# A change to a kernel

A Trainium2 kernel in raw Bass. Each change is traced through the code before it is run; then its result is given, and at the end why.

## The inputs

The reference program's inputs, by name, type and shape:

~~~text
L0_attn_x: float32 [8, 512, 128]
L0_attn_proj_mat: float32 [8, 128]
L0_attn_Wq: float32 [128, 128]
L0_attn_bq: float32 [128]
L0_attn_Wk: float32 [128, 128]
L0_attn_bk: float32 [128]
L0_attn_Wv: float32 [128, 128]
L0_attn_bv: float32 [128]
L0_attn_Wo: float32 [128, 128]
L0_attn_bo: float32 [128]
L0_ffn_W1: float32 [8, 128, 512]
L0_ffn_b1: float32 [8, 512]
L0_ffn_W2: float32 [8, 512, 128]
L0_ffn_b2: float32 [8, 128]
L0_ffn_Wr: float32 [128, 8]
L0_ffn_br: float32 [8]
~~~

## The kernel

This version passes the check below. Parts that the changes do not touch are left out, as marked.

~~~python
import math
from contextlib import ExitStack
import concourse.bass as bass
from concourse import mybir
F32 = mybir.dt.float32
U32 = mybir.dt.uint32
BF16 = mybir.dt.bfloat16
F16 = mybir.dt.float16
ALU = mybir.AluOpType
ACT = mybir.ActivationFunctionType
AX = mybir.AxisListType
P = 128
BATCH, LEN = 8, 512
LT = LEN // P
TILES = BATCH * LT
HEADS, DH = 16, 8
HG = 4
G = HEADS // HG
PADH = P // G
FEAT = 128
SPL = 3
PADW = PADH + DH
STK = SPL * SPL * DH
EXP, HID, HT = 8, 512, 4
UC = 1024
UNITS = 2 * HG * G * LEN // UC
# ... lines 27 to 33 stand in the diff
MAGIC = 12582912.0
# ... lines 35 to 37 left out
MAGIC_LAST = 0.5 - 1.0 / 256
TOPK = 2
ROWS = BATCH * LEN
REGION = ROWS + P
XW = P + 3
N_TILES = 72
UNROLL = 8
RING_X = UNROLL
QUAD = UNROLL // 2
AHEAD = 2
# ... lines 48 to 55 stand in the diff
    return sum((x in POOL_SQ) == pool for x in range(u))
def build(nc, x, proj, Wq, bq, Wk, bk, Wv, bv, Wo, bo, W1, b1, W2, b2, Wr, br,
          c_ident, c_negi, c_mask, c_iota, c_base, c_tile, c_tri, c_tok, c_pad, out):
    parts_dram = nc.dram_tensor("parts_dram", [BATCH, 2, SPL, P, LEN], BF16).ap()
    routed_dram = nc.dram_tensor("routed_dram", [(EXP + 1) * REGION, XW], F32).ap()
# ... lines 61 to 64 left out
    with ctx:
        def sb(name, shape, dt=F32):
            return ctx.enter_context(nc.sbuf_tensor(name, shape, dt))
        def sem(name):
            return ctx.enter_context(nc.semaphore(name))
        ident = sb("ident", [P, P])
# ... lines 71 to 76 left out
        wo_perm = sb("wo_perm", [P, P])
# ... lines 78 to 84 left out
        bo_bc = sb("bo_bc", [P, P])
# ... lines 86 to 92 stand in the diff
        base = sb("base", [P, EXP])
        base_0 = sb("base_0", [P, EXP])
# ... lines 95 to 100 stand in the diff
        xr_T = sb("xr_T", [P, LEN])
# ... lines 102 to 108 left out
        slot_k = sb("slot_k", [P, TOPK, LT, EXP])
# ... lines 110 to 116 stand in the diff
        warm = sb("warm", [P, LT])
        x_all = sb("x_all", [P, TILES, P])
        x_in = sb("x_in", [P, LT, P])
# ... lines 120 to 127 stand in the diff
        kvT = sb("kvT", [P, 2, FEAT])
# ... lines 129 to 134 left out
        mv = sb("mv", [P, LT, 2])
# ... lines 136 to 163 stand in the diff
        rstd_f = take(BATCH * LT).rearrange("p (r t) -> p r t", r=BATCH)
        shift_f = take(BATCH * LT).rearrange("p (r t) -> p r t", r=BATCH)
        ang = ctx.enter_context(nc.psum_tensor("ang", [P, 3, UC], F32))
        misc = ctx.enter_context(nc.psum_tensor("misc", [P, 2, 512], F32))
        banks = [ang[:, i // 2, (i % 2) * 512:(i % 2) * 512 + 512] for i in range(6)] + \
# ... lines 169 to 175 stand in the diff
            "angles", "rounded", "reduced", "sines", "sq_v", "sq_p",
            "xT_mm", "xT_ev", "q_mm", "q_ev", "k_mm", "k_ev", "v_mm", "v_ev", "split", "parts_out",
            "kvT_mm", "kvT_ev", "kv_mm", "kv_ev", "c_mm", "c_ev", "out_mm", "out_ev", "wo_mm",
# ... lines 179 to 192 stand in the diff
        block = ctx.enter_context(nc.Block())
        def wait(eng, name, per, b, off):
            sm = s[name] if isinstance(name, str) else name
            if isinstance(b, int):
                if per * b + off > 0:
                    eng.wait_ge(sm, per * b + off)
            else:
                eng.wait_ge(sm, b * per + off)
        def hold(eng, name, per, b, off):
            wait(eng, name, per, b, off)
            if not isinstance(b, int):
                eng.sem_inc(s["held"], 1)
        def back(i, r, n):
            return (i, r - n) if r >= n else (i - 1, r - n + UNROLL)
        def dense(pads):
            return pads.rearrange("p n (a w) -> p n a w", a=HG)[:, :, :, 0:DH]
        tile8 = [P, LT, EXP]
        def over(v, shape):
            return v.broadcast_to(shape)
# ... lines 212 to 227 left out
            eng.tensor_tensor(f, f, p[:, 0, :], ALU.subtract).then_inc(s["split"], 1)
            hold(eng, "split", 6, b, n + 1)
            eng.tensor_copy(p[:, 1, :], f).then_inc(s["split"], 1)
            wait(eng, "split", 6, b, n + 2)
            eng.tensor_tensor(p[:, 2, :], f, p[:, 1, :], ALU.subtract).then_inc(s["split"], 1)
# ... lines 233 to 238 left out
        def _(sp):
# ... lines 240 to 275 left out
            for dst, src in ((iota[:, :], c_iota.partition_broadcast(P)), (base[:, :], c_base.partition_broadcast(P)),
                             (base_0[:, :], c_base.partition_broadcast(P)), (tile_no[:, :], c_tile.partition_broadcast(P)),
                             (tri[:, :], c_tri), (pad_rows[:, :], c_pad)):
                sp.dma_start(dst, src).then_inc(s["wload"], 16)
# ... lines 280 to 307 stand in the diff
                    hold(sp, "y_at_ok", TOPK, i, r // QUAD + 1 - TOPK)
                    hold(sp, "xb_ok", UNROLL, i, r + 1 - RING_X)
                sp.dma_start(xg[:, r, :], routed_dram[bass.ds(row, P), :]).then_inc(x_in_sem[r], 16)
# ... lines 311 to 316 stand in the diff
            for r in range(UNROLL):
                sp.wait_ge(y_sem[r], 16 * N_TILES // UNROLL)
# ... lines 319 to 327 left out
        def _(pe):
# ... lines 329 to 352 left out
            for i in (1, 2):
                mm = pe.transpose(raw_bank[1][:, (i - 1) * P:i * P], w_raw[:, i, :], ident[:, :])
# ... lines 355 to 357 left out
            pe.wait_ge(s["negi_in"], 16)
# ... lines 359 to 365 stand in the diff
                    pe.wait_ge(s["raw_ev"], 2)
# ... lines 367 to 397 left out
            def reduce_turns(b, ph, u):
                wait(pe, "rounded", UNITS, b, u + 1)
                for t in range(2):
                    mm = pe.matmul(ang[:, slot(ph, u), t * 512:(t + 1) * 512], negi[:, :],
                                   turns[:, u % 2, t * 512:(t + 1) * 512], start=False, stop=True,
                                   skip_group_check=True)
                mm.then_inc(s["reduced"], 1)
# ... lines 405 to 451 left out
            def wo_product(b):
                wait(pe, "out_ev", 1, b, 1)
                for t in range(LT):
                    mm = pe.matmul(misc[:, 1, t * P:(t + 1) * P], outT[:, t * P:(t + 1) * P], woT[:, :],
                                   start=True, stop=True)
                mm.then_inc(s["wo_mm"], 1)
            def rows_T(b, *free):
                wait(pe, "xn_ok", 1, b, 1)
                wait(pe, *free)
                for t in range(LT):
                    mm = pe.transpose(misc[:, 1, t * P:(t + 1) * P], rows_s[:, t, 0:P], ident[:, :])
                mm.then_inc(s["xr_mm"], 1)
            def logits(b, *free):
                wait(pe, "xr_ev", 1, b, 1)
                wait(pe, *free)
                for t in range(LT):
                    mm = pe.matmul(misc[:, 1, t * EXP:(t + 1) * EXP], xr_T[:, t * P:(t + 1) * P], wr_s[:, :],
                                   start=True, stop=True)
                mm.then_inc(s["lg_mm"], 1)
            def ranks(b, *free):
                wait(pe, "picked", 1, b, 1)
                wait(pe, *free)
                o = misc[:, 1, :]
                n = LT * EXP
                pe.matmul(o[:, 0:n], tri[:, :], picks[:, :], start=True, stop=False, skip_group_check=True)
                for t in range(1, LT):
                    pe.matmul(o[:, t * EXP:n], ones_b[:, :], picks[:, 0:n - t * EXP],
                              start=False, stop=False, skip_group_check=True)
                for t in range(LT):
# ... lines 481 to 486 stand in the diff
                for u in range(UNITS):
# ... lines 488 to 493 stand in the diff
                        x_T(b + 1, *(("q_ev", 1, b, 1) if first else ("v_ev", 1, b, 1)))
# ... lines 495 to 498 left out
                    if u == 2 and not first:
                        out_product(b - 1, 3, 0)
# ... lines 501 to 516 stand in the diff
                        kv_turn(b)
# ... lines 518 to 532 left out
            first_heads(2)
# ... lines 534 to 576 stand in the diff
                mm.then_inc(s["h_t"], 1)
            def second_layer(i, r):
                wait(pe, "h_e", UNROLL, i, r + 1)
                wait(pe, "y_e", UNROLL, i, r - 1)
                for j in range(HT):
                    mm = pe.matmul(y_bank[r % 2][:, 0:P], hidT[:, r % 2, j * P:(j + 1) * P],
                                   w_now[:, r % W_RING, AT_W2 + j * P:AT_W2 + (j + 1) * P],
                                   start=(j == 0), stop=(j == HT - 1))
# ... lines 585 to 599 stand in the diff
            def out_evac(b):
                wait(act, "out_mm", HG, b, HG)
                wait(act, "c_ev", 1, b, 1)
                wait(act, "wo_mm", 1, b, 0)
                act.activation(outT[:, :], misc[:, 1, :], ACT.Identity, bias=c_sum[:, :]).then_inc(s["out_ev"], 1)
# ... lines 605 to 612 left out
            def sines(b, ph, u):
# ... lines 614 to 621 left out
                act.activation(f[:, 1, :], a, ACT.Sin, scale=TWO_PI / 2).then_inc(s["sines"], 1)
# ... lines 623 to 628 stand in the diff
                for t in range(LT):
                    ins = act.activation(rows_s[:, t, 0:P], y[:, t, :], ACT.Identity,
                                         bias=shift[:, t:t + 1], scale=rstd[:, t:t + 1])
                ins.then_inc(s["xn_ok"], 1)
            act.dma_start(ident[:, :], c_ident).then_inc(s["k_in"], 16)
            act.dma_start(x_in[:, :, :], x_rows[0]).then_inc(s["xin_in"], 16)
            for dst, src in ((bqk[0:1, :], bk.unsqueeze(0)), (bqk[1:2, :], bq.unsqueeze(0))):
# ... lines 636 to 641 stand in the diff
            proj_evac(0, 0, 1)
            proj_evac(0, 1, 0)
            act.wait_ge(s["sel_mm"], 1)
            for half in range(2):
                at = slice(half * LEN // 2, (half + 1) * LEN // 2)
                act.activation(stk[:, 0, 0, :, at], sel_out[0:STK, :, at], ACT.Copy).then_inc(s["sel_ev"], 1)
            def body(b, ph):
# ... lines 649 to 654 stand in the diff
                        normalize(b - 1)
                    if u in (6, 7) and not last:
                        proj_evac(b + 1, u - 6, 1)
                    if u == 8 and not first:
# ... lines 659 to 681 stand in the diff
                               experts[:, bass.ds(x_e, 1), :].rearrange("p a n -> p (a n)"), ACT.Copy)\
                    .then_inc(s["w_ok"], 1)
            def gates(i, q):
                at = slice(q * QUAD, (q + 1) * QUAD)
                wait(act, "gap_ok", TOPK, i, q + 1)
                wait(act, "y_e", UNROLL, i, (q - 1) * QUAD)
                act.activation(gate[:, at, :], gap[:, at, :], ACT.Sigmoid, scale=2.0).then_inc(s["gate_ok"], 1)
                wait(act, "gate_ok", TOPK, i, q + 1)
            def scale_input(i, r):
                if r % QUAD == 0:
                    gates(i, r // QUAD)
                wait(act, "xb_ok", UNROLL, i, r + 1)
                x_b = xb[:, r % W_RING, :]
# ... lines 695 to 702 stand in the diff
                        scale_input(*back(i, r, 1))
# ... lines 704 to 713 left out
        def _(dve):
            dve.memset(zero_t[:, :], 0.0).then_inc(s["consts"], 1)
            dve.memset(minus_2[:, :], -2.0)
            dve.memset(minus_half[:, :], -0.5)
# ... lines 718 to 723 stand in the diff
            def permuted(w, bank, col):
# ... lines 725 to 739 left out
            dve.tensor_scalar(bqk_t[:, :], raw_bank[0][:, P:P + 2], TURN, None, ALU.mult).then_inc(s["raw_ev"], 1)
# ... lines 741 to 819 left out
                                  over(br_bc[:, :].unsqueeze(1), tile8), ALU.add).then_inc(s["lg_ok"], 1)
# ... lines 821 to 844 left out
            def residual(b):
                wait(dve, "wo_mm", 1, b, 1)
                dve.wait_ge(s["bo_ok"], BATCH)
                dve.wait_ge(s["wload"], 16 * N_WLOADS)
                xb = x_all[:, b * LT:(b + 1) * LT, :] if isinstance(b, int) else x_all[:, bass.ds(b * LT, LT), :]
                dve.tensor_tensor(y[:, :, :], misc[:, 1, :].rearrange("p (t d) -> p t d", t=LT), xb, ALU.add)\
# ... lines 851 to 857 stand in the diff
            def body(b, ph):
                first = isinstance(b, int) and b == 0
                last = isinstance(b, int) and b == BATCH - 1
                for u in range(UNITS):
# ... lines 862 to 867 stand in the diff
                    for step, piece in (() if first else AFTER_ROUND):
# ... lines 869 to 873 left out
                        square(b, u - 2)
# ... lines 875 to 880 stand in the diff
                        late_setup()
# ... lines 882 to 892 left out
            sequences(body)
# ... lines 894 to 936 stand in the diff
                dve.tensor_copy(xgT[:, r % 2, :], xT_bank[r % 2][:, 0:P]).then_inc(s["xT_e"], 1)
            def relu(i, r):
                wait(dve, "h_t", UNROLL, i, r + 1)
# ... lines 940 to 966 left out
            def output(i, r):
                wait(dve, "y_t", UNROLL, i, r + 1)
                wait(dve, "xbg_ok", UNROLL, i, r + 1)
                wait(dve, y_sem[r], 16, i, 0)
# ... lines 971 to 982 stand in the diff
                        if r == AHEAD:
# ... lines 984 to 1003 left out
        def _(pool):
# ... lines 1005 to 1012 left out
            def rsqrt(per, n, base):
                wait(pool, "ln_aggr", per, n, base + 1)
                pool.tensor_tensor(rstd[:, :], mv[:, :, 1], eps_t[:, :], ALU.add).then_inc(s["ln_eps"], 1)
                wait(pool, "ln_eps", per, n, base + 1)
                pool.tensor_tensor(shift[:, :], zero_t[:, :], mv[:, :, 0], ALU.subtract)
                pool.tensor_tensor(rstd[:, :], rstd[:, :], half_t[:, :], ALU.pow).then_inc(s["ln_pow"], 1)
                wait(pool, "ln_pow", per, n, base + 1)
                pool.tensor_tensor(shift[:, :], shift[:, :], rstd[:, :], ALU.mult).then_inc(s["ln_shift"], 1)
# ... lines 1021 to 1055 left out
            def slots_of_picks(b):
                wait(pool, "slot_ok", 1, b, 1)
# ... lines 1058 to 1077 stand in the diff
                wait(pool, "y_e", UNROLL, i, r + 1 - W_RING)
                pool.tensor_tensor(xb[:, r % W_RING, :], xg[:, r % RING_X, 0:P], w_now[:, r % W_RING, AT_B2:AT_B1],
# ... lines 1080 to 1086 stand in the diff
                        hold(pool, "y_e", UNROLL, j, q + 1)
# ... lines 1088 to 1134 left out
~~~

## The check

Each version is built for the chip and then run in the instruction-level simulator with its race detector on. The run must end, and the outputs must be finite and agree with the reference within bounds. A version can fail by a data race, a semaphore race, a deadlock, NaN or inf, wrong values, a read of memory that it has not written, or a refusal by the build. The simulator fills memory that was never written with NaN and refuses most reads of bytes that still belong to an earlier tile.

## Change 1, to the kernel above

~~~diff
--- before.py
+++ after.py
@@ -27,7 +27,7 @@
 HALF = UNITS // 2
 RING = 3
 KV_STEP = [4, 5, 6, 7, 8, 9, 10, 11]
-N_WLOADS = 14
+N_WLOADS = 12
 N_SETUP = 8
 POOL_SQ = (1, 3, 4, 6, 8, 10, 12)
 TURN = 1.0 / (2.0 * math.pi * math.sqrt(DH))
@@ -48,8 +48,11 @@
 SEND_LAG = 3
 AT_W2, AT_B2, AT_B1 = HID, 2 * HID, 2 * HID + P
 WROW = AT_B1 + HT
-EARLY = HG * G * LEN // 2 // WROW
 W_RING = 4
+EARLY_TILES = 40
+EARLY_BATCHES = 6
+BIAS_E = EXP // 2
+ADDS_ON_DVE = 24
 def slot(phase, u):
     return (UNITS * phase + u) % RING
 def before(u, pool):
@@ -86,7 +89,6 @@
         pr = sb("pr", [STK, 3, FEAT])
         prb = sb("prb", [STK, 3, FEAT], BF16)
         proj_stk = sb("proj_stk", [STK, FEAT], BF16)
-        sel = sb("sel", [P, SPL, G, STK], BF16)
         wr_s = sb("wr_s", [P, EXP])
         br_bc = sb("br_bc", [P, EXP])
         iota = sb("iota", [P, EXP])
@@ -95,6 +97,7 @@
         tile_no = sb("tile_no", [P, N_TILES])
         tri = sb("tri", [P, P], F16)
         ones_b = sb("ones_b", [P, P], F16)
+        part_32 = sb("part_32", [P, 1])
         pad_rows = sb("pad_rows", [P, XW])
         rows_s = sb("rows_s", [P, LT, XW])
         ends_u = sb("ends_u", [P, EXP], U32)
@@ -110,7 +113,6 @@
         slots = sb("slots", [P, TOPK, LT], U32)
         b1_raw = sb("b1_raw", [EXP * HT, P])
         b1_s = sb("b1_s", [P, EXP * HT])
-        b2_s = sb("b2_s", [EXP, P])
         eps_t = sb("eps_t", [P, LT])
         half_t = sb("half_t", [P, LT])
         zero_t = sb("zero_t", [P, LT])
@@ -120,8 +122,10 @@
         xT = sb("xT", [P, LEN])
         qk_f = sb("qk_f", [P, 2, LEN])
         parts = sb("parts", [P, 2, SPL, LEN], BF16)
-        weights_mem = sb("weights_mem", [P, EXP * WROW])
-        stk = weights_mem[0:STK, 0:HG * G * LEN].bitcast(BF16).rearrange("p (s a g n) -> p s a g n", s=2, a=HG, g=G)
+        stk = sb("stk", [STK, 2, HG, G, LEN], BF16)
+        experts = sb("experts", [P, EXP, WROW])
+        n_sel = SPL * G * STK
+        sel = experts[:, 0, 0:n_sel // 2].bitcast(BF16).rearrange("p (i g r) -> p i g r", i=SPL, g=G)
         v_pad = sb("v_pad", [P, LT, G, HG * PADW])
         turns = sb("turns", [P, 2, UC], F16)
         feats = sb("feats", [P, HALF, 2, UC])
@@ -136,28 +140,35 @@
         rstd = sb("rstd", [P, LT])
         shift = sb("shift", [P, LT])
         fflat = feats[:, :, :, :].rearrange("p a b c -> p (a b c)")
-        experts = weights_mem[:, :].rearrange("p (e n) -> p e n", e=EXP)
         free_at = [0]
         def take(n):
             free_at[0] += n
             return fflat[:, free_at[0] - n:free_at[0]]
+        fflat_early = HALF // 2 * 2 * UC
         w_now = take(W_RING * WROW).rearrange("p (r n) -> p r n", r=W_RING)
         xg = take(RING_X * XW).rearrange("p (r n) -> p r n", r=RING_X)
         xb = take(W_RING * P).rearrange("p (r n) -> p r n", r=W_RING)
         xgT = take(2 * P).rearrange("p (r n) -> p r n", r=2)
         hidT = take(2 * HID).rearrange("p (r n) -> p r n", r=2)
-        y_row = take(UNROLL * P).rearrange("p (r n) -> p r n", r=UNROLL)
         first_pick = take(UNROLL).rearrange("p (r n) -> p r n", r=UNROLL)
         spare = take(UNROLL).rearrange("p (r n) -> p r n", r=UNROLL)
         gap = take(UNROLL).rearrange("p (r n) -> p r n", r=UNROLL)
         gate = take(UNROLL).rearrange("p (r n) -> p r n", r=UNROLL)
         y_at = take(UNROLL).rearrange("p (r n) -> p r n", r=UNROLL).bitcast(U32)
-        ended = take(N_TILES * EXP).rearrange("p (i e) -> p i e", i=N_TILES)
+        assert free_at[0] <= fflat_early
+        y_row = take(UNROLL * P).rearrange("p (r n) -> p r n", r=UNROLL)
         assert free_at[0] >= BATCH * TOPK * LEN
-        tiles_f = take(4 * EXP).rearrange("p (k e) -> p k e", k=4)
-        tab_f = take(6 * N_TILES).rearrange("p (k i) -> p k i", k=6)
-        tab_row = take(N_TILES).bitcast(U32)
-        tab_e = take(N_TILES).bitcast(U32)
+        tflat = qk_f[:, :, :].rearrange("p s n -> p (s n)")
+        table_at = [0]
+        def cut(n):
+            table_at[0] += n
+            return tflat[:, table_at[0] - n:table_at[0]]
+        ended = cut(EARLY_TILES * EXP).rearrange("p (i e) -> p i e", i=EARLY_TILES)
+        tiles_f = cut(8 * EXP).rearrange("p (k e) -> p k e", k=8)
+        e_f, start_f, row_f = (cut(EARLY_TILES) for _ in range(3))
+        e_w, spare_f = (cut(N_TILES) for _ in range(2))
+        tab_row, tab_e = (cut(N_TILES).bitcast(U32) for _ in range(2))
+        bias_part = (xT[:, :], x_in[:, :, :].rearrange("p t d -> p (t d)"))
         y_back = fflat[:, 0:BATCH * TOPK * LEN].rearrange("p (r k t d) -> p r k t d", r=BATCH, k=TOPK, t=LT)
         stats_f = take(BATCH * LT * 6).rearrange("p (r t n) -> p r t n", r=BATCH, t=LT)
         mv_f = take(BATCH * LT * 2).rearrange("p (r t n) -> p r t n", r=BATCH, t=LT)
@@ -169,7 +180,7 @@
                 [misc[:, i, :] for i in range(2)]
         raw_bank = banks[4:6]
         sel_out = ang[:, 1:3, :].rearrange("p s (g n) -> p (s g) n", n=LEN)
-        xT_bank, h_bank, y_bank = banks[0:2], banks[2:4], banks[6:8]
+        xT_bank, h_bank, y_bank = banks[0:2], banks[2:4], banks[4:6]
         s = {n: sem(n) for n in (
             "k_in", "qv_in", "bias_in", "proj_in", "negi_in", "late_in", "wload", "xload", "xin_in", "v_zero", "consts",
             "raw_T", "raw_ev", "pad_ok", "setup", "sel_0", "sel_ok", "sel_mm", "sel_ev",
@@ -179,14 +190,13 @@
             "y_ok", "bo_ok", "ln_stat", "ln_aggr", "ln_eps", "ln_pow", "ln_shift", "xn_ok", "xr_mm", "xr_ev",
             "lg_mm", "lg_ok", "top_ok", "idx_ok", "no_ok", "off_ok", "hot_ok", "picked", "meta", "rk_mm", "slot_ok", "based",
             "slotk_ok", "slots_ok", "scattered", "pads_at", "pads_in", "rt", "tab_ok",
-            "w1_in", "b1_mm", "b1_ok", "b2_mm", "b2_ok", "gap_ok", "gate_ok", "xbg_ok",
+            "w1_in", "w2_in", "b1_in", "b2_in", "b1_mm", "b1_ok", "bp_mm", "bp_ev", "b2_mm", "b2_ok", "gap_ok", "gate_ok", "xbg_ok",
             "xT_t", "xT_e", "h_t", "h_e", "y_t", "y_e", "w_ok", "xb_ok", "pick1", "pick2", "y_at_ok",
             "sum2", "fin_stat", "fin_aggr", "fin_eps", "fin_rstd", "fin_shift", "stored",
             "fin_ok",
             "held",
         )}
         stk_in = [[sem(f"stk_in{side}{g}") for g in range(HG)] for side in range(2)]
-        w2_in = [sem(f"w2_in{part}") for part in range(2)]
         x_in_sem = [sem(f"x_tile_in{r}") for r in range(RING_X)]
         y_sem = [sem(f"y_sent{r}") for r in range(UNROLL)]
         y_in_sem = [sem(f"y_in{r}") for r in range(BATCH)]
@@ -280,28 +290,29 @@
             own = c_tok.rearrange("(q t) s c -> s q t c", t=LT)
             for q in range(LT):
                 sp.dma_start(rows_s[q * P // LT:(q + 1) * P // LT, :, P:P + 2], own[q]).then_inc(s["wload"], 16)
-            sp.dma_start(b1_raw[:, :], b1.rearrange("e (j p) -> (e j) p", p=P)).then_inc(s["wload"], 16)
-            sp.dma_start(b2_s[:, :], b2).then_inc(s["wload"], 16)
+            def load_second(lo, hi):
+                for x_e in range(lo, hi):
+                    sp.dma_start(experts[:, x_e, AT_W2:AT_B2].rearrange("p (j d) -> p j d", j=HT),
+                                 W2[x_e].rearrange("(j p) d -> p j d", p=P)).then_inc(s["w2_in"], 16)
+            def load_first(lo, hi):
+                sp.dma_start(experts[:, lo:hi, 0:HID], W1[lo:hi].rearrange("e d h -> d e h")).then_inc(s["w1_in"], 16)
             for b in range(1, BATCH - 1):
                 load_x(b + 1)
                 stack(b)
+                if b == 1:
+                    load_second(0, BIAS_E)
+                    sp.dma_start(experts[:, :, AT_B2:AT_B1], b2.unsqueeze(0).broadcast_to([P, EXP, P]))\
+                        .then_inc(s["b2_in"], 16)
+                if b == 2:
+                    load_second(BIAS_E, EXP)
+                if b in (3, 4):
+                    load_first((b - 3) * BIAS_E, (b - 2) * BIAS_E)
             stack(BATCH - 1)
             sp.dma_start(routed_dram[EXP * REGION:EXP * REGION + P, :], pad_rows[:, :]).then_inc(s["pads_in"], 16)
-            for part, (lo, hi) in enumerate(((0, EARLY), (EARLY, EXP))):
-                sp.wait_ge(s["angles"], UNITS * (BATCH - 1) + HALF * (part + 1))
-                for x_e in range(lo, hi):
-                    sp.dma_start(experts[:, x_e, AT_W2:AT_B2].rearrange("p (j d) -> p j d", j=HT),
-                                 W2[x_e].rearrange("(j p) d -> p j d", p=P)).then_inc(w2_in[part], 16)
-                sp.dma_start(experts[:, lo:hi, 0:HID], W1[lo:hi].rearrange("e d h -> d e h")).then_inc(s["w1_in"], 16)
-            sp.wait_ge(s["pads_at"], 1)
-            ends = nc.values_load_multi_w_load_instructions(
-                ends_u[0:1, :], engines=[mybir.EngineType.SP], min_val=0, max_val=EXP * REGION - P)[1]
-            for end in ends:
-                sp.dma_start(routed_dram[bass.ds(end, P), :], pad_rows[:, :]).then_inc(s["pads_in"], 16)
             sp.wait_ge(s["tab_ok"], 2)
             rows = entries(mybir.EngineType.SP, tab_row, 0, (EXP + 1) * REGION - P)
-            sp.wait_ge(s["scattered"], 16 * TOPK * TILES)
-            sp.wait_ge(s["pads_in"], 16 * (EXP + 1))
+            sp.wait_ge(s["scattered"], 16 * TOPK * LT * EARLY_BATCHES)
+            sp.wait_ge(s["out_mm"], HG * (BATCH - 1) + HG // 2)
             def load_tile(i, r, row):
                 if i:
                     hold(sp, "xT_t", UNROLL, i, r + 1 - RING_X)
@@ -311,6 +322,15 @@
             for r in range(UNROLL):
                 load_tile(0, r, rows[r])
             for i in range(1, N_TILES // UNROLL):
+                if i == EARLY_TILES // UNROLL:
+                    sp.wait_ge(s["pads_at"], 1)
+                    ends = nc.values_load_multi_w_load_instructions(
+                        ends_u[0:1, :], engines=[mybir.EngineType.SP], min_val=0, max_val=EXP * REGION - P)[1]
+                    for end in ends:
+                        sp.dma_start(routed_dram[bass.ds(end, P), :], pad_rows[:, :]).then_inc(s["pads_in"], 16)
+                    sp.wait_ge(s["tab_ok"], 4)
+                    sp.wait_ge(s["scattered"], 16 * TOPK * TILES)
+                    sp.wait_ge(s["pads_in"], 16 * (EXP + 1))
                 rows = entries(mybir.EngineType.SP, tab_row, i, (EXP + 1) * REGION - P)
                 for r in range(UNROLL):
                     load_tile(i, r, rows[r])
@@ -359,7 +379,10 @@
             def wo_turn():
                 pe.wait_ge(s["pad_ok"], 2)
                 pe.wait_ge(s["xT_ev"], 2)
-                pe.transpose(misc[:, 0, 0:P], wo_perm[:, :], ident[:, :]).then_inc(s["raw_T"], 1)
+                pe.transpose(misc[:, 0, 0:P], wo_perm[:, :], ident[:, :])
+                pe.wait_ge(s["b1_in"], 16)
+                pe.transpose(misc[:, 0, P:P + EXP * HT], b1_raw[:, :], ident[0:EXP * HT, 0:EXP * HT])\
+                    .then_inc(s["raw_T"], 1)
             def first_heads(i):
                 if i == 0:
                     pe.wait_ge(s["sel_ok"], 1)
@@ -481,6 +504,23 @@
                     mm = pe.matmul(o[:, n:n + EXP], ones_b[:, :], picks[:, t * EXP:(t + 1) * EXP],
                                    start=False, stop=(t == LT - 1), skip_group_check=True)
                 mm.then_inc(s["rk_mm"], 1)
+            def bias_partial(h, *free):
+                pe.wait_ge(s["w2_in"], 16 * EXP)
+                pe.wait_ge(s["b1_ok"], 1)
+                wait(pe, *free)
+                for x_e in range(h * BIAS_E, (h + 1) * BIAS_E):
+                    at = (x_e % BIAS_E) * P
+                    for j in range(HT):
+                        b1_col = b1_s[:, x_e * HT + j:x_e * HT + j + 1]
+                        mm = pe.matmul(misc[32 * j:32 * j + 32, 0, at:at + P], b1_col.broadcast_to([P, 32]),
+                                       experts[:, x_e, AT_W2 + j * P:AT_W2 + (j + 1) * P],
+                                       start=True, stop=True, skip_group_check=True)
+                mm.then_inc(s["bp_mm"], 1)
+            def bias_final(h, *free):
+                pe.wait_ge(s["bp_ev"], h + 1)
+                wait(pe, *free)
+                pe.matmul(misc[:, 1, :], part_32[:, :].broadcast_to([P, P]), bias_part[h], start=True, stop=True)\
+                    .then_inc(s["b2_mm"], 1)
             def body(b, ph):
                 first = isinstance(b, int) and b == 0
                 last = isinstance(b, int) and b == BATCH - 1
@@ -488,6 +528,8 @@
                     angles(b, ph, u)
                     if not (first and u == 0):
                         reduce_turns(b, ph, u - 1)
+                    if last and u in (0, 2):
+                        bias_partial(u // 2, *(("v_ev", 1, b, 1) if u == 0 else ("bp_ev", 1, 0, 1)))
                     if u == 0 and not first:
                         out_product(b - 1, 2, 0)
                     if u == 1 and not last:
@@ -501,16 +543,18 @@
                     if u == 3 and not first:
                         out_product(b - 1, 3, 1)
                     if u in KV_STEP:
-                        kv_product(b, KV_STEP.index(u), *(("raw_ev", 1, b, 3) if first else ("v_ev", 1, b, 1) if last
+                        kv_product(b, KV_STEP.index(u), *(("raw_ev", 1, b, 3) if first else ("bp_ev", 1, 0, 2) if last
                                                              else ("xT_ev", 1, b, 2)))
                     if u == 4 and not first:
                         wo_product(b - 1)
+                    if last and u in (6, 7):
+                        bias_final(u - 6, *(("y_ok", 1, b, 0) if u == 6 else ("b2_ok", 1, 0, 1)))
                     if u == 6 and not last:
                         project(0, 1, b + 1, *(("v_ev", 1, b, 1) if first else ("y_ok", 1, b, 0)))
                     if u == 7 and not last:
                         project(1, 1, b + 1, "k_ev", 1, b, 2)
                     if u == 8 and not first:
-                        rows_T(b - 1, *(("y_ok", 1, b, 0) if last else ("q_ev", 1, b, 2)))
+                        rows_T(b - 1, *(("b2_ok", 1, 0, 2) if last else ("q_ev", 1, b, 2)))
                     if u == 9 and not first:
                         logits(b - 1, "xr_ev", 1, b, 0)
                     if u == 12:
@@ -534,43 +578,18 @@
             pe.wait_ge(s["setup"], N_SETUP)
             sequences(body)
             e = BATCH
-            reduce_turns(e, e % RING, -1)
-            for hg in (2, 3):
-                for a in range(2):
-                    out_product(e - 1, hg, a)
-            wo_product(e - 1)
-            def expert_biases(lo, hi):
-                if lo == 0:
-                    pe.wait_ge(s["sines"], UNITS * BATCH)
-                    pe.transpose(banks[5][:, 0:EXP * HT], b1_raw[:, :], ident[0:EXP * HT, 0:EXP * HT])\
-                        .then_inc(s["b1_mm"], 1)
-                    pe.wait_ge(s["b1_ok"], 1)
-                for x_e in range(lo, hi):
-                    if x_e in (0, EARLY):
-                        part = (0, EARLY).index(x_e)
-                        pe.wait_ge(w2_in[part], 16 * (EARLY, EXP - EARLY)[part])
-                    o = banks[3 + x_e // 4][:, (x_e % 4) * P:(x_e % 4 + 1) * P]
-                    pe.matmul(o, ident[0:EXP, x_e:x_e + 1].broadcast_to([EXP, P]), b2_s[:, :],
-                              start=True, stop=False)
-                    for j in range(HT):
-                        mm = pe.matmul(o, b1_s[:, x_e * HT + j:x_e * HT + j + 1].broadcast_to([P, P]),
-                                       experts[:, x_e, AT_W2 + j * P:AT_W2 + (j + 1) * P],
-                                       start=False, stop=(j == HT - 1))
-                mm.then_inc(s["b2_mm"], 1)
-            expert_biases(0, EXP // 2)
-            rows_T(e - 1, "y_ok", 1, e, 0)
-            logits(e - 1, "xr_ev", 1, e, 0)
-            ranks(e - 1, "lg_ok", 1, e, 0)
-            expert_biases(EXP // 2, EXP)
-            pe.wait_ge(s["based"], BATCH)
             def x_turn(i, r):
                 wait(pe, x_in_sem[r % RING_X], 16, i, 16 * (r // RING_X) + 16)
                 wait(pe, "xT_e", UNROLL, i, r - 1)
+                if i == 0 and r < 2:
+                    pe.wait_ge(s["sines"], UNITS * BATCH - 1)
                 pe.transpose(xT_bank[r % 2][:, 0:P], xg[:, r % RING_X, 0:P], ident[:, :]).then_inc(s["xT_t"], 1)
             def first_layer(i, r):
                 wait(pe, "xT_e", UNROLL, i, r + 1)
                 wait(pe, "w_ok", UNROLL, i, r + 1)
                 wait(pe, "h_e", UNROLL, i, r - 1)
+                if i == 0 and r < 2:
+                    pe.wait_ge(s["sines"], UNITS * BATCH)
                 for j in range(HT):
                     mm = pe.matmul(h_bank[r % 2][:, j * P:(j + 1) * P], w_now[:, r % W_RING, j * P:(j + 1) * P],
                                    xgT[:, r % 2, :], start=True, stop=True)
@@ -585,15 +604,29 @@
                 mm.then_inc(s["y_t"], 1)
             def steps(i, head, tail):
                 for r in range(UNROLL):
+                    n = UNROLL * i + r
                     if not tail:
                         first_layer(i, r)
+                    if n == 0:
+                        wo_product(e - 1)
+                    if n == 6:
+                        rows_T(e - 1, "y_ok", 1, e, 0)
+                    if n == 8:
+                        logits(e - 1, "xr_ev", 1, e, 0)
+                    if n == 14:
+                        ranks(e - 1, "lg_ok", 1, e, 0)
                     if not (head and r < 1) and not (tail and r > 0):
                         second_layer(*back(i, r, 1))
                     if not tail and not (r >= UNROLL - 2 and isinstance(i, int)
                                          and i == N_TILES // UNROLL - 1):
                         x_turn(i, r + 2)
+            reduce_turns(e, e % RING, -1)
+            out_product(e - 1, 2, 0)
+            out_product(e - 1, 2, 1)
             x_turn(0, 0)
             x_turn(0, 1)
+            out_product(e - 1, 3, 0)
+            out_product(e - 1, 3, 1)
             tile_steps(steps)
         @block.scalar
         def _(act):
@@ -623,6 +656,10 @@
             def rows_evac(b):
                 wait(act, "xr_mm", 1, b, 1)
                 act.activation(xr_T[:, :], misc[:, 1, :], ACT.Copy).then_inc(s["xr_ev"], 1)
+            def bias_evac(h):
+                act.wait_ge(s["bp_mm"], h + 1)
+                act.wait_ge(s["v_mm"], BATCH)
+                act.activation(bias_part[h], misc[:, 0, :], ACT.Copy).then_inc(s["bp_ev"], 1)
             def normalize(b):
                 wait(act, "ln_shift", 1, b, 1)
                 wait(act, "scattered", 16 * TOPK * LT, b, 0)
@@ -636,6 +673,7 @@
                 act.dma_start(dst, src).then_inc(s["bias_in"], 16)
             act.dma_start(mask[:, :], c_mask).then_inc(s["proj_in"], 16)
             act.dma_start(negi[:, :], c_negi).then_inc(s["negi_in"], 16)
+            act.dma_start(b1_raw[:, :], b1.rearrange("e (j p) -> (e j) p", p=P)).then_inc(s["b1_in"], 16)
             act.wait_ge(s["consts"], 1)
             act.activation(warm[:, :], zero_t[:, :], ACT.Sin)
             act.wait_ge(s["raw_ev"], 1)
@@ -649,6 +687,8 @@
                 first = isinstance(b, int) and b == 0
                 last = isinstance(b, int) and b == BATCH - 1
                 for u in range(UNITS):
+                    if last and u in (1, 3):
+                        bias_evac(u // 2)
                     if u == 3 and not first:
                         out_evac(b - 1)
                     if u == 7 and not first:
@@ -659,23 +699,11 @@
                         rows_evac(b - 1)
                     sines(b, ph, u)
             sequences(body)
-            out_evac(BATCH - 1)
-            act.wait_ge(s["b1_mm"], 1)
-            b1_T = banks[5][:, 0:EXP * HT]
-            act.activation(experts[:, :, AT_B1:WROW], b1_T.rearrange("p (e j) -> p e j", e=EXP), ACT.Copy,
-                           scale=-1.0)
-            act.activation(b1_s[:, :], b1_T, ACT.Copy).then_inc(s["b1_ok"], 1)
-            normalize(BATCH - 1)
-            rows_evac(BATCH - 1)
             act.activation(warm[:, :], zero_t[:, :], ACT.Sigmoid)
-            for h in range(2):
-                act.wait_ge(s["b2_mm"], h + 1)
-                act.activation(experts[:, h * EXP // 2:(h + 1) * EXP // 2, AT_B2:AT_B1],
-                               banks[3 + h].rearrange("p (e d) -> p e d", e=EXP // 2), ACT.Copy)\
-                    .then_inc(s["b2_ok"], 1)
             act.wait_ge(s["w1_in"], 32)
             act.wait_ge(s["b2_ok"], 2)
             act.wait_ge(s["tab_ok"], 2)
+            act.wait_ge(s["out_mm"], HG * (BATCH - 1) + HG // 2)
             def weights(i, r, x_e):
                 wait(act, "y_e", UNROLL, i, r + 1 - W_RING)
                 act.activation(w_now[:, r % W_RING, :],
@@ -695,8 +723,17 @@
                 act.activation(x_b, x_b, ACT.Copy, scale=gate[:, r, :]).then_inc(s["xbg_ok"], 1)
             def steps(i, head, tail):
                 if not tail:
+                    if i == EARLY_TILES // UNROLL:
+                        act.wait_ge(s["tab_ok"], 4)
                     x_e = entries(mybir.EngineType.Activation, tab_e, i, EXP - 1)
                 for r in range(UNROLL):
+                    n = UNROLL * i + r
+                    if n == 1:
+                        out_evac(BATCH - 1)
+                    if n == 4:
+                        normalize(BATCH - 1)
+                    if n == 7:
+                        rows_evac(BATCH - 1)
                     if not tail:
                         weights(i, r, x_e[r])
                     if not (head and r < 1) and not (tail and r > 0):
@@ -718,6 +755,7 @@
             dve.memset(eps_t[:, :], EPS)
             dve.memset(ones_b[:, :], 1.0)
             dve.memset(half_t[:, :], -0.5)
+            dve.memset(part_32[:, :], 1.0 / 32)
             def x_evac(b):
                 wait(dve, "xT_mm", 1, b, 1)
                 dve.tensor_copy(xT[:, :], misc[:, 0, :]).then_inc(s["xT_ev"], 1)
@@ -851,7 +889,91 @@
                     .then_inc(s["y_ok"], 1)
             def wo_evac():
                 dve.wait_ge(s["raw_T"], 3)
+                b1_T = misc[:, 0, P:P + EXP * HT]
+                dve.tensor_copy(b1_s[:, :], b1_T)
+                dve.tensor_scalar(experts[:, :, AT_B1:WROW], b1_T.rearrange("p (e j) -> p e j", e=EXP), -1.0, None,
+                                  ALU.mult).then_inc(s["b1_ok"], 1)
                 dve.tensor_copy(woT[:, :], misc[:, 0, 0:P]).then_inc(s["raw_ev"], 1)
+            def bias_add(h):
+                dve.wait_ge(s["b2_mm"], h + 1)
+                dve.wait_ge(s["b2_in"], 16)
+                b2_h = experts[:, h * BIAS_E:(h + 1) * BIAS_E, AT_B2:AT_B1]
+                dve.tensor_tensor(b2_h, misc[:, 1, :].rearrange("p (e d) -> p e d", e=BIAS_E), b2_h, ALU.add)\
+                    .then_inc(s["b2_ok"], 1)
+            n_rt = [0]
+            def rchain(ins):
+                n_rt[0] += 1
+                ins.then_inc(s["rt"], 1)
+                dve.wait_ge(s["rt"], n_rt[0])
+            cnt, full, cum_a, cum_b, used, whole, gain, first_at = (tiles_f[:, k, :] for k in range(8))
+            late_n = N_TILES - EARLY_TILES
+            def counted(bias):
+                rchain(dve.tensor_tensor(cnt, base[:, :], base_0[:, :], ALU.subtract))
+                rchain(dve.tensor_scalar(cnt, cnt, 1.0 / P, bias, ALU.mult, ALU.add))
+                rchain(dve.tensor_scalar(whole, cnt, MAGIC, -MAGIC, ALU.add, ALU.add))
+            def summed(src, a, b):
+                for dst, prev, d in ((a, src, 1), (b, a, 2), (a, b, 4)):
+                    dve.tensor_copy(dst[:, 0:d], prev[:, 0:d])
+                    rchain(dve.tensor_tensor(dst[:, d:EXP], prev[:, d:EXP], prev[:, 0:EXP - d], ALU.add))
+            def ended_by(n, ends):
+                cube = [P, n, EXP]
+                rchain(dve.tensor_tensor(ended[:, 0:n, :], over(tile_no[:, 0:n].unsqueeze(2), cube),
+                                         over(ends.unsqueeze(1), cube), ALU.is_ge))
+            def begun(n, steps):
+                cube = [P, n, EXP]
+                rchain(dve.tensor_reduce(e_f[:, 0:n], ended[:, 0:n, :], AX.X, ALU.add))
+                rchain(dve.tensor_tensor(ended[:, 0:n, :], ended[:, 0:n, :], over(steps.unsqueeze(1), cube), ALU.mult))
+                rchain(dve.tensor_reduce(start_f[:, 0:n], ended[:, 0:n, :], AX.X, ALU.add))
+            def early_counts(b):
+                dve.wait_ge(s["split"], 6 * BATCH)
+                dve.wait_ge(s["based"], EARLY_BATCHES)
+                counted(-MAGIC_LAST)
+                dve.tensor_copy(full, whole)
+                summed(whole, cum_a, cum_b)
+            def early_ends(b):
+                ended_by(EARLY_TILES, cum_a)
+                rchain(dve.tensor_tensor(used, full, cum_a, ALU.subtract))
+                rchain(dve.tensor_scalar(used, used, float(EARLY_TILES), 0.0, ALU.add, ALU.max))
+                rchain(dve.tensor_tensor(used, used, full, ALU.min))
+            def early_starts(b):
+                begun(EARLY_TILES, full)
+                rchain(dve.tensor_scalar(spare_f, tile_no[:, :], float(P), None, ALU.mult))
+            def early_table(b):
+                n = EARLY_TILES
+                rchain(dve.tensor_tensor(start_f, tile_no[:, 0:n], start_f, ALU.subtract))
+                rchain(dve.tensor_scalar(start_f, start_f, float(P), None, ALU.mult))
+                rchain(dve.scalar_tensor_tensor(out=row_f, in0=e_f, scalar=float(REGION), in1=start_f,
+                                                op0=ALU.mult, op1=ALU.add))
+                dve.tensor_copy(e_w[:, 0:n], e_f)
+                dve.tensor_copy(tab_row[:, 0:n], row_f).then_inc(s["tab_ok"], 1)
+                dve.tensor_copy(tab_e[:, 0:n], e_f).then_inc(s["tab_ok"], 1)
+            def late_counts():
+                dve.wait_ge(s["based"], BATCH)
+                dve.tensor_copy(ends_u[:, :], base[:, :]).then_inc(s["pads_at"], 1)
+                counted(MAGIC_LAST)
+                rchain(dve.tensor_tensor(full, whole, used, ALU.subtract))
+                dve.tensor_copy(gain[:, EXP - 1:EXP], whole[:, EXP - 1:EXP])
+                rchain(dve.tensor_tensor(gain[:, 0:EXP - 1], whole[:, 0:EXP - 1], used[:, 1:EXP], ALU.subtract))
+                summed(full, cum_a, cum_b)
+            def late_ends():
+                ended_by(late_n, cum_a)
+                rchain(dve.tensor_scalar(first_at, used, float(P), None, ALU.mult))
+            def late_starts():
+                begun(late_n, gain)
+            def late_table():
+                n = late_n
+                e_l, s_l, r_l, in_use = e_f[:, 0:n], start_f[:, 0:n], row_f[:, 0:n], ended[:, 0:n, 0]
+                rchain(dve.tensor_tensor(s_l, tile_no[:, 0:n], s_l, ALU.subtract))
+                rchain(dve.tensor_scalar(s_l, s_l, float(P), first_at[:, 0:1], ALU.mult, ALU.add))
+                rchain(dve.tensor_scalar(in_use, e_l, float(EXP), None, ALU.is_lt))
+                rchain(dve.tensor_tensor(s_l, s_l, in_use, ALU.mult))
+                rchain(dve.scalar_tensor_tensor(out=r_l, in0=e_l, scalar=float(REGION), in1=s_l,
+                                                op0=ALU.mult, op1=ALU.add))
+                rchain(dve.tensor_scalar(e_w[:, EARLY_TILES:N_TILES], e_l, float(EXP - 1), None, ALU.min))
+                dve.tensor_copy(tab_row[:, EARLY_TILES:N_TILES], r_l).then_inc(s["tab_ok"], 1)
+                dve.tensor_copy(tab_e[:, EARLY_TILES:N_TILES], e_w[:, EARLY_TILES:N_TILES]).then_inc(s["tab_ok"], 1)
+            EARLY_TABLE = ((0, early_counts), (1, early_ends), (2, early_starts), (3, early_table))
+            LAST_ROUND = ((7, bias_add), (8, bias_add))
             BEFORE_ROUND = ((6, moments), (10, take_logits), (13, move_base))
             AFTER_ROUND = ((5, residual), (10, largest))
             AFTER_SQUARE = ((5, statistics), (10, which), (12, take_ranks), (13, slot_numbers))
@@ -862,6 +984,9 @@
                     for step, piece in (() if first else BEFORE_ROUND):
                         if u == step:
                             piece(b - 1)
+                    for step, piece in (LAST_ROUND if last else ()):
+                        if u == step:
+                            piece(u - LAST_ROUND[0][0])
                     round_turns(b, ph, u)
                     if u == 11:
                         kvT_evac(b)
@@ -875,6 +1000,9 @@
                     for step, piece in (() if first else AFTER_SQUARE):
                         if u == step:
                             piece(b - 1)
+                    for step, piece in (EARLY_TABLE if last else ()):
+                        if u == step:
+                            piece(b)
                     if u == 1 and not last:
                         x_evac(b + 1)
                     if first and u == 1:
@@ -894,43 +1022,9 @@
             e = BATCH
             square(e, -2)
             square(e, -1)
-            for piece in (residual, statistics, moments, take_logits, largest, which, take_ranks, move_base,
-                          slot_numbers):
-                piece(e - 1)
-            n_rt = [0]
-            def rchain(ins):
-                n_rt[0] += 1
-                ins.then_inc(s["rt"], 1)
-                dve.wait_ge(s["rt"], n_rt[0])
-            dve.wait_ge(s["based"], BATCH)
-            dve.wait_ge(s["out_ev"], BATCH)
-            cnt, full, cum_a, cum_b = (tiles_f[:, k, :] for k in range(4))
-            dve.tensor_copy(ends_u[:, :], base[:, :]).then_inc(s["pads_at"], 1)
-            rchain(dve.tensor_tensor(cnt, base[:, :], base_0[:, :], ALU.subtract))
-            rchain(dve.tensor_scalar(cnt, cnt, 1.0 / P, MAGIC_LAST, ALU.mult, ALU.add))
-            rchain(dve.tensor_scalar(full, cnt, MAGIC, -MAGIC, ALU.add, ALU.add))
-            src, dst = full, cum_a
-            for d in (1, 2, 4):
-                dve.tensor_copy(dst[:, 0:d], src[:, 0:d])
-                rchain(dve.tensor_tensor(dst[:, d:EXP], src[:, d:EXP], src[:, 0:EXP - d], ALU.add))
-                src, dst = dst, (cum_b if dst is cum_a else cum_a)
-            cube = [P, N_TILES, EXP]
-            rchain(dve.tensor_tensor(ended, over(tile_no[:, :].unsqueeze(2), cube), over(src.unsqueeze(1), cube),
-                                     ALU.is_ge))
-            e_f, start_f, in_use, e_w, row_f, spare_f = (tab_f[:, k, :] for k in range(6))
-            rchain(dve.tensor_scalar(spare_f, tile_no[:, :], float(P), None, ALU.mult))
-            rchain(dve.tensor_reduce(e_f, ended, AX.X, ALU.add))
-            rchain(dve.tensor_tensor(ended, ended, over(full.unsqueeze(1), cube), ALU.mult))
-            rchain(dve.tensor_reduce(start_f, ended, AX.X, ALU.add))
-            rchain(dve.tensor_tensor(start_f, tile_no[:, :], start_f, ALU.subtract))
-            rchain(dve.tensor_scalar(in_use, e_f, float(EXP), float(P), ALU.is_lt, ALU.mult))
-            rchain(dve.tensor_tensor(start_f, start_f, in_use, ALU.mult))
-            rchain(dve.scalar_tensor_tensor(out=row_f, in0=e_f, scalar=float(REGION), in1=start_f,
-                                            op0=ALU.mult, op1=ALU.add))
-            rchain(dve.tensor_scalar(e_w, e_f, float(EXP - 1), None, ALU.min))
-            dve.tensor_copy(tab_row, row_f).then_inc(s["tab_ok"], 1)
-            dve.tensor_copy(tab_e, e_w).then_inc(s["tab_ok"], 1)
-            dve.wait_ge(s["tab_ok"], 2)
+            LAST_PIECES = ((0, residual), (1, statistics), (2, moments), (9, take_logits), (10, largest), (11, which),
+                           (15, take_ranks), (16, move_base), (17, slot_numbers))
+            LATE_TABLE = ((18, late_counts), (20, late_ends), (22, late_starts), (24, late_table))
             def x_evac_tile(i, r):
                 wait(dve, "xT_t", UNROLL, i, r + 1)
                 wait(dve, "h_t", UNROLL, i, r - 1)
@@ -971,12 +1065,27 @@
                 dve.scalar_tensor_tensor(out=y_row[:, r, :], in0=y_bank[r % 2][:, 0:P], scalar=gate[:, r, :],
                                          in1=xb[:, r % W_RING, :], op0=ALU.mult, op1=ALU.add)\
                     .then_inc(s["y_e"], 1)
+            def add_input(i, r):
+                wait(dve, x_in_sem[r % RING_X], 16, i, 16)
+                wait(dve, "w_ok", UNROLL, i, r + 1)
+                wait(dve, "y_e", UNROLL, i, r + 1 - W_RING)
+                dve.tensor_tensor(xb[:, r % W_RING, :], xg[:, r % RING_X, 0:P], w_now[:, r % W_RING, AT_B2:AT_B1],
+                                  ALU.add).then_inc(s["xb_ok"], 1)
             def steps(i, head, tail):
                 for r in range(UNROLL):
+                    n = UNROLL * i + r
+                    if n < ADDS_ON_DVE:
+                        add_input(i, r)
                     if not tail:
                         relu(i, r)
                     if not (head and r < 1) and not (tail and r > 0):
                         output(*back(i, r, 1))
+                    for step, piece in LAST_PIECES:
+                        if n == step:
+                            piece(e - 1)
+                    for step, piece in LATE_TABLE:
+                        if n == step:
+                            piece()
                     if not tail:
                         if not (r >= UNROLL - 2 and isinstance(i, int) and i == N_TILES // UNROLL - 1):
                             x_evac_tile(*((i, r + 2) if r < UNROLL - 2 else (i + 1, r + 2 - UNROLL)))
@@ -1058,20 +1167,15 @@
                 for k in range(TOPK):
                     ins = pool.tensor_tensor(slot_k[:, k, :, :], hot[:, k, :, :], slot_m[:, :, :], ALU.mult)
                 ins.then_inc(s["slotk_ok"], 1)
-            def send_rows(b, k):
+            def send_rows(b, k, tiles=range(LT)):
                 hold(pool, "slots_ok", 1, b, 1)
                 hold(pool, "meta", 1, b, 1)
-                for t in range(LT):
+                for t in tiles:
                     pool.indirect_dma_start(routed_dram, bass.IndirectOffsetOnAxis(slots[:, k, t:t + 1], 0),
                                             rows_s[:, t, :], None).then_inc(s["scattered"], 16)
             sequences(body)
             square(BATCH, -2)
             square(BATCH, -1)
-            rsqrt(1, BATCH - 1, 0)
-            chosen(BATCH - 1)
-            slots_of_picks(BATCH - 1)
-            for k in range(TOPK):
-                send_rows(BATCH - 1, k)
             def add_input(i, r):
                 wait(pool, x_in_sem[r % RING_X], 16, i, 16)
                 wait(pool, "w_ok", UNROLL, i, r + 1)
@@ -1080,7 +1184,16 @@
                                    ALU.add).then_inc(s["xb_ok"], 1)
             def steps(i, head, tail):
                 for r in range(UNROLL):
-                    if not tail:
+                    n = UNROLL * i + r
+                    if n == 3:
+                        rsqrt(1, BATCH - 1, 0)
+                    if n == 13:
+                        chosen(BATCH - 1)
+                    if n == 17:
+                        slots_of_picks(BATCH - 1)
+                    if 19 <= n < 19 + TOPK * LT:
+                        send_rows(BATCH - 1, (n - 19) // LT, ((n - 19) % LT,))
+                    if not tail and n >= ADDS_ON_DVE:
                         add_input(i, r)
                     if not (head and r < SEND_LAG) and not (tail and r >= SEND_LAG):
                         j, q = back(i, r, SEND_LAG)
~~~

### Trace

1. Hunks in order.
- Constants: `N_WLOADS` 14 to 12; new `EARLY_TILES = 40`, `EARLY_BATCHES = 6`, `ADDS_ON_DVE = 24`.
- SBUF: `stk` and `experts` become separate tensors; `sel` is a view of `experts[:, 0, ...]`; `b2_s` goes; `part_32` is new; the tables move from `fflat` to `qk_f`; bias partials go to `xT` and `x_in`.
- PSUM: `y_bank` becomes banks 4 and 5.
- SP: W1, W2 and b2 loads move into the sequence phase; the pads move to tile group 5.
- PE: b1 transpose in `wo_turn`, `bias_partial`, `bias_final`, last-batch work inside the tile steps.
- ACT: `bias_evac`; last-batch pieces at n = 1, 4, 7.
- DVE: `bias_add`, early and late tables, last pieces by n, `add_input` for n < 24.
- Pool: last pieces at n = 3, 13, 17, 19 to 26; `add_input` for n >= 24.

2. `N_WLOADS`. Two `wload` DMAs leave (`b1_raw`, `b2_s`), so 14 becomes 12. `b1_raw` now increments `b1_in`, and `wo_turn` waits for 16 before it transposes. Consistent.

3. Space. `stk` is 2·4·4·512 bf16 = 32768 bytes, `experts` 8·1156·4 = 36992, `feats` 65536, `x_all` 16384. Growth is about 30 KiB less `sel` (1728) and `b2_s` (512). Many allocations are left out, so the total cannot be formed.

4. `sel` occupies 432 words of expert 0, inside columns 0:512, which only `load_first(0, 4)` writes, at b = 3. The b1, b2 and W2 columns lie beyond. Does that load follow the last `sel` read? It is issued after `stack(3)`, whose body is left out; `sel_mm` belongs to the setup. No printed line shows a conflict.

5. Bias sum. `bias_partial` writes `misc[32j:32j+32, 0, ...]` with `start=True`, one quadrant per j, each group a single matmul, so the zero region clears no sum still being accumulated. `bias_final` weights 128 partitions by 1/32, which gives the sum over the four j. Order: partial 0 at u=0 waits `v_ev` 8; `bias_evac(0)` at ACT u=1; partial 1 at u=2 waits `bp_ev` 1; `kv_product` at u=4 waits `bp_ev` 2. Bank 7: `bias_final(0)` waits `y_ok` 7, which is `residual(6)`; final 1 waits `b2_ok` 1; `rows_T` waits `b2_ok` 2. DVE's adds at u=7 and u=8 stand before that unit's rounding, and PE's finals at 6 and 7 need no later rounding. No cycle.

6. Tables. Words cut: 320 + 64 + 120 + 144 + 144 = 792, of 1024 in `qk_f`. `early_counts` waits `split` 48, after the last reads of `qk_f`, and `based` 6. Six batches give 6144 rows = 48 tiles; eight remainders each at most 127/128 leave at least 41 full tiles, so 40 early tiles exist. Rounding with -127/256 gives the floor. `used` clips 40 minus the preceding tiles to [0, full]. The late table writes columns 40 to 71, while groups 0 to 4 read 0 to 39. Sound.

7. Can `sp.wait_ge(s["scattered"], 768)` be met by batch 6's DMAs? The Trainium skill's DMA page warns that DMAs sharing a semaphore can fill each other's counts. Here `normalize(6)` waits `scattered` 16·8·6 = 768 before batch 6 is even normalised, so its sends come after all 768. Closed.

8. Early reuse of `feats`. The takes through `y_at` end at 4624+1048+512+256+1024+40 = 7504, below 8192. SP and ACT wait `out_mm` 30, two head groups of batch 7. `y_row` reaches 8528, past 8192, but is written only after `y_t`, which PE issues after its last `out_product`. Closed.

9. PSUM. Last unit u=15 in phase 1 has slot 31 % 3 = 1, u=14 slot 0. `xT_bank` (slot 0) waits `sines` 127; `h_bank` (slot 1) waits 128; `y_bank` (slot 2) is used later still. Misc bank 1 no longer belongs to the tile loop. Closed.

10. Interleaving. PE n=0 `wo_product` waits `out_ev`, from ACT n=1; DVE `residual` at n=0 waits for that. ACT n=4 needs Pool n=3, which needs DVE n=2. PE n=6, ACT n=7, PE n=8, DVE n=9 to 11, Pool 13, PE 14, DVE 15 and 16, Pool 17, DVE 17 run forward. No cycle shows.

11. `xb_ok` now has two producers: DVE for tiles 0 to 23, Pool for 24 on. ACT's `scale_input` waits the plain total, `wait(act, "xb_ok", UNROLL, i, r + 1)`. For tile 23 that is 24. Can Pool's increment for tile 24 arrive before DVE's for tile 23?
- Pool tile 24 waits x_in_sem[0], `w_ok` 25 and `y_e` 8·3+0+1-4 = 21.
- `w_ok` 25 comes from ACT's `weights(24)`, issued after `scale_input(22)`, which needs `xb_ok` 23, and before `scale_input(23)`.
- `y_e` 21 comes from DVE's output of tile 20, in DVE step 21. Pool's preceding send of tile 20 asks the same 21.
- The load of tile 24 asks `xb_ok` 17 and an early `xT_t`.
None of these names DVE's add of tile 23.

12. DVE after its add of tile 22 (`xb_ok` = 23): relu 22, output 21, then `late_starts` with its chained reductions at n = 22, then `x_evac_tile`, all before add 23. Meanwhile ACT can finish `scale_input(22)` and `weights(24)`, and Pool can add tile 24, making `xb_ok` 24. `scale_input(23)` then passes and scales `xb[:, 3, :]` in place before DVE has written tile 23 there. Pool's scatter calls at n = 19 to 23 delay it perhaps, but time is not order. Some Pool lines (1088 to 1134) are left out; no printed one supplies an edge.

13. The same count guards SP: tile 31 reloads `xg` slot 7 on `xb_ok` 24, which Pool's increment can equally supply while tile 23's `xg` is still unread by that add.

14. Weighing. Sums, banks, tables and waits elsewhere close. The fault met first is the handover at tile 24, where increments from two unordered engines can satisfy one wait. A race detector sees it on the semaphore; the data race on `xb` follows from it. The forecast is a semaphore race, with the unseen Pool lines as the main doubt.

Verdict before the run: it fails with a semaphore race (chance of passing: 30 in 100).

### Result

The version failed with a data race.

~~~text
RaceCondition: Single-core race (core 0)
WRITE(feats) without proper synchronization with prior op WRITE(feats) which is Activation instruction #404, but this WRITE is only synchronized with Activation instructions through #401.
Prior Instruction I-6912 : ACT Activation wait:S[xb_ok]>=24 out=[dt.float32@feats_set+6056:[[16384, 128], [1, 128]]] in=[dt.float32@feats_set+6056:[[16384, 128], [1, 128]], 0, dt.float32@feats_set+7495:[[16384, 128], [1, 1]], 0] func=ActivationFunctionType.Copy  update:S[xbg_ok]++1
Current Instruction I-9303 : DVE TensorTensor wait:S[y_e]>=20 out=[dt.float32@feats_set+6056:[[16384, 128], [1, 128]]] in=[dt.float32@feats_set+5541:[[16384, 128], [1, 128]], dt.float32@feats_set+4492:[[16384, 128], [1, 128]]] op=AluOpType.add  update:S[xb_ok]++1
~~~

## Trying a fix

Steps 11 and 12 found this fault. Activation #404, which waited `xb_ok` 24, is `scale_input` of tile 23; DVE's I-9303 is `add_input` of that tile, both at 6056 = 5672 + 3·128. Pool's first add needs DVE's 24 increments before it; this also closes step 13.

~~~diff
--- before.py
+++ after.py
@@ -1194,4 +1194,6 @@
                     if 19 <= n < 19 + TOPK * LT:
                         send_rows(BATCH - 1, (n - 19) // LT, ((n - 19) % LT,))
+                    if n == ADDS_ON_DVE:
+                        pool.wait_ge(s["xb_ok"], ADDS_ON_DVE)
                     if not tail and n >= ADDS_ON_DVE:
                         add_input(i, r)
~~~

Every Pool increment now follows DVE's 24, so ACT's wait for 24 and SP's reload of slot 7 count only DVE's adds. DVE's add of tile 23 asks its load, `w_ok` 24 and `y_e` 20, none of which needs Pool's tile 24, so no cycle arises. No space is added. The remaining risk is a fault after tile 23, in the late tables, pads or final reuse of `feats`, which the first one may have hidden. Chance of passing: 80 in 100.

The patched version passed the check.

The run confirms the patched version within the simulator; it was not run on a chip. The added wait cures the fault: all of Pool's increments follow DVE's 24, so ACT's wait and SP's reload are both covered. It gives up the overlap of Pool's add of tile 24 with DVE's add of tile 23 and keeps the rest of the change. The one hunk was tested alone.

## Why change 1 failed

The rule: a wait for a count does not say which work is done where an increment that it does not mean to count can stand in for one that it means to count, and is ordered neither after the wait nor after the increments that it means to count. Here Pool's increment for tile 24 was such an increment for ACT's wait for 24. Before the change Pool alone made all adds, in order. A chip would be harmed if the same order occurred (not run): ACT scales tile 19's old contents, DVE then writes tile 23 unscaled, and `output` adds that. The Trainium skill's overview says engines synchronise only through semaphores.

The trace in hindsight. Steps 11 and 12 reached the real cause, with the right tile, slot and counts. Step 14 went wrong: "A race detector sees it on the semaphore; the data race on `xb` follows from it." It assumed, without a line to rest on, that the checker would name the semaphore before the memory. Step 12 already held the printed evidence for a data race. `act.activation(x_b, x_b, ...)` and DVE's `dve.tensor_tensor(xb[:, r % W_RING, :], ...)` write the same slot, and once the wait is met by Pool no edge remains between them. Two unordered writes to the same memory are a data race.

Step 13's second exposure stands as far as the printed code shows. The load of tile 31 also waits `y_at_ok` 6, whose producer is not printed, and the message names only the other race. In the patched version the count of 24 that this load asks for is made by DVE's adds alone.

Step 3 subtracts twice: giving `stk` its own memory adds 32768 bytes (32 KiB), and about 30 KiB is what is left after `sel` and `b2_s` are taken off; this does not bear on the failure.

To carry over. When a change splits one producer's work between two engines that still raise one semaphore, take the wait at the handover and ask whether the second engine's first increment can stand in for the first engine's last. If it can, find the memory which that wait guarded, because the unordered accesses there may be what is reported.
